# A change to a kernel

A Trainium2 kernel in Tile for eight cores. Each change is traced through the code before it is run; then its result is given, and at the end why.

## The inputs

From the reference program:

~~~python
kernel_name = 'mk_metaformer_d1_conv_nhwc768_r2_e43b19'
~~~

The reference program's inputs, by name, type and shape, before any split over the cores:

~~~text
x: bfloat16 [4, 32, 32, 384]
L0_conv_in_proj_w: bfloat16 [384, 384]
L0_conv_conv_w: bfloat16 [192, 1, 3, 3]
L0_conv_conv_b: bfloat16 [192]
L0_conv_x_proj_w: bfloat16 [4, 56, 192]
L0_conv_dt_projs_w: bfloat16 [4, 192, 24]
L0_conv_dt_projs_b: bfloat16 [4, 192]
L0_conv_A_logs: bfloat16 [768, 16]
L0_conv_Ds: bfloat16 [768]
L0_conv_out_norm_g: bfloat16 [192]
L0_conv_out_norm_b: bfloat16 [192]
L0_conv_out_proj_w: bfloat16 [384, 192]
L0_ffn_Wg: bfloat16 [8, 384]
L0_ffn_bg: bfloat16 [8]
L0_ffn_W1: bfloat16 [8, 469, 384]
L0_ffn_W2: bfloat16 [8, 469, 384]
L0_ffn_W3: bfloat16 [8, 384, 469]
~~~

## The kernel

This version passes the check below. Parts that the changes do not touch are left out, as marked.

~~~python
import numpy as np
import concourse.bass as bass
import concourse.tile as tile
from concourse import mybir
from concourse.libnrt import PhysicalAddress
from concourse.replica_groups import get_dma_mask_from_physical, get_hbm_peer, logical_to_physical_core_id
BF = mybir.dt.bfloat16
F32 = mybir.dt.float32
I32 = mybir.dt.int32
A = mybir.AluOpType
AF = mybir.ActivationFunctionType
AX = mybir.AxisListType
DS = bass.ds
GROUPS = [list(range(8))]
D = 384
DI = 192
N = 16
R = 24
L = 1024
F = 469
E = 8
NBLK = 15
NP = 8
BS = 64
NT = 8
PB = ("core_a", "core_b")
ALL = ("core_a", "core_b", "hbm")
def input_shard_spec():
    return {
        "x": (PB, None, None, None),
        "L0_conv_x_proj_w": ("hbm", None, None),
        "L0_conv_dt_projs_w": ("hbm", None, None),
        "L0_conv_dt_projs_b": ("hbm", None),
        "L0_conv_A_logs": ("hbm", None),
        "L0_conv_Ds": ("hbm",),
        "L0_ffn_W1": (ALL, None, None),
        "L0_ffn_W2": (ALL, None, None),
        "L0_ffn_W3": (ALL, None, None),
    }
def _consts(nc):
    import ml_dtypes
    bf = ml_dtypes.bfloat16
    eye = np.eye(128, dtype=np.float32)
    flip = eye[::-1].copy()
    tri = np.triu(np.ones((128, 128), np.float32), 1)
    i64 = np.tile(np.eye(64, dtype=np.float32), (2, 2))
    io = np.tile(np.arange(128, dtype=np.float32)[None, :], (128, 1))
    blk = np.concatenate([eye, flip, tri, i64, io], axis=1).astype(bf)
    blks = np.arange(NBLK, dtype=np.float32)[None, :]
    pslot = -np.arange(128, dtype=np.float32)[:, None] - 128.0 * np.arange(NP, dtype=np.float32)[None, :]
    bst = np.tile(blks, (128, 1))
    erow = np.tile((8.0 - np.arange(8, dtype=np.float32))[None, :], (128, 1))
    thr = np.tile((BS * np.arange(NT, dtype=np.float32))[None, :], (128, 1))
# ... lines 54 to 56 left out
def _rank_addr(arm, r):
    base = arm.logical - arm.logical % 8
    return PhysicalAddress.from_phys(logical_to_physical_core_id(base + r, arm.node_id_4, trn_type="TRN2"))
def kernel(tc, ins, outs):
    nc = tc.nc
    V, G, S, T, SY = nc.vector, nc.gpsimd, nc.scalar, nc.tensor, nc.sync
    ins = {k: v[tuple(slice(None) for _ in v.shape)] for k, v in ins.items()}
    out = outs[0][:, :, :, :]
    xin = ins["x"].rearrange("b h w d -> (b h w) d")
    pid = nc.partition_id()
    par = pid % 2
    cblk, cmisc = _consts(nc)
    def psview(t, n):
        return t[:].rearrange("p (a b) -> p a b", b=n)
    def gsplit(t):
        return t[:].rearrange("p (q c) -> p c q", c=8)
    import contextlib
    st = contextlib.ExitStack()
    with st:
        P = st.enter_context(tc.sbuf_pool(name="keep", bufs=1))
        PS = st.enter_context(tc.psum_pool(name="ps", bufs=2))
        DR = st.enter_context(tc.tile_pool(name="dr", bufs=1, space=bass.MemoryType.DRAM))
        mid = contextlib.ExitStack()
        M = mid.enter_context(tc.sbuf_pool(name="mid", bufs=1))
        pro = contextlib.ExitStack()
        Q = pro.enter_context(tc.sbuf_pool(name="pro", bufs=1))
        man = contextlib.ExitStack()
        man.enter_context(tc.manual_schedule())
        x_sb = P.tile([128, 8, D], BF, name="x_sb")
        cb = P.tile([128, 640], BF, name="cb")
        wip = Q.tile([128, 3, D], BF, name="wip")
        cwn = Q.tile([128, 2, 9], BF, name="cwn")
        cbias = P.tile([128, 2], BF, name="cbias")
        wx = Q.tile([56, 2, DI], BF, name="wx")
        wdt = Q.tile([128, 2, 2, R], BF, name="wdt")
        alog = P.tile([128, 3, N], BF, name="alog")
        dsb = P.tile([128, 3, 1], BF, name="dsb")
        dtb = P.tile([128, 3, 1], BF, name="dtb")
        msc = P.tile([128, NP + NBLK + 8 + NT], F32, name="msc")
        gbc = P.tile([128, DI], BF, name="gbc")
        bbc = P.tile([128, DI], BF, name="bbc")
        bgb = P.tile([1, E], BF, name="bgb")
        wgn = P.tile([8, D], BF, name="wgn")
        won = P.tile([128, 3, DI], BF, name="won")
        def load_t(q, dst, src2d):
            v = src2d.rearrange("(k d) n -> d k n", k=2)
            q.dma_start(dst[:, 0:2, :], v[0:128])
            q.dma_start(dst[0:64, 2, :], v[128:192, 0])
            q.dma_start(dst[64:128, 2, :], v[128:192, 1])
        S.dma_start(cb[:], cblk[:, :])
        load_t(G, alog, ins["L0_conv_A_logs"])
        G.dma_start(wip[:], ins["L0_conv_in_proj_w"].rearrange("(a p) d -> p a d", p=128))
        for c in range(8):
            (S if c % 2 else SY).dma_start(x_sb[:, c, :], xin[DS((par * (7 - 2 * c) + c) * 128, 128), :])
        scr = P.tile([128, 1], F32, name="scr")
        eps6 = P.tile([128, 1], F32, name="eps6")
        eps5 = P.tile([128, 1], F32, name="eps5")
        wz = Q.tile([128, 512], BF, name="wz")
        V.memset(eps5[:], 1e-5)
        V.memset(eps6[:], 1e-6)
        V.memset(wz[:], 0.0)
        def preload(fn):
            S.activation(scr[:], eps5[:], fn)
        preload(AF.Exp)
        cw_in = ins["L0_conv_conv_w"].rearrange("d a h w -> d (a h w)")
        cbv = ins["L0_conv_conv_b"].unsqueeze(1)
        G.dma_start(cwn[:, 0, :], cw_in[0:128, :])
        G.dma_start(cwn[0:64, 1, :], cw_in[128:192, :])
        G.dma_start(cwn[64:128, 1, :], cw_in[128:192, :])
        SY.dma_start(wx[:], ins["L0_conv_x_proj_w"].rearrange("k c d -> c k d"))
        wdv = ins["L0_conv_dt_projs_w"].rearrange("k d r -> d k r")
        SY.dma_start(wdt[:, :, 0, :], wdv[0:128])
        SY.dma_start(wdt[0:64, :, 1, :], wdv[128:192])
        SY.dma_start(cbias[:, 0:1], cbv[0:128, :])
        SY.dma_start(cbias[0:64, 1:2], cbv[128:192, :])
        SY.dma_start(cbias[64:128, 1:2], cbv[128:192, :])
        load_t(SY, dtb, ins["L0_conv_dt_projs_b"].rearrange("k d -> (k d)").unsqueeze(1))
        load_t(SY, dsb, ins["L0_conv_Ds"].unsqueeze(1))
        SY.dma_start(msc[:], cmisc[:, :])
        SY.dma_start(gbc[:], ins["L0_conv_out_norm_g"].partition_broadcast(128))
        SY.dma_start(bbc[:], ins["L0_conv_out_norm_b"].partition_broadcast(128))
        SY.dma_start(bgb[:], ins["L0_ffn_bg"].unsqueeze(0))
        SY.dma_start(wgn[:], ins["L0_ffn_Wg"][:, :])
        SY.dma_start(won[:], ins["L0_conv_out_proj_w"].rearrange("(a p) d -> p a d", p=128))
        ident, tri, i2 = cb[:, 0:128], cb[:, 256:384], cb[:, 384:512]
        i64, iota = cb[:, 384:448], cb[:, 512:640]
        perm = P.tile([128, 128], BF, name="perm")
        ones = P.tile([128, 128], BF, name="ones")
        onesf = P.tile([128, 128], F32, name="onesf")
        G.memset(ones[:], 1.0)
        G.memset(onesf[:], 1.0)
        WP = 4608
        wall = P.tile([128, E, WP], BF, name="wall")
        wallf = wall[:].rearrange("p e f -> p (e f)")
        xs = [P.tile([128, L], BF, name=f"xs{i}") for i in range(3)]
        dt01 = M.tile([128, 2, L], F32, name="dt01", tag="dt01")
        dt2 = M.tile([128, L], F32, name="dt2")
        dt = [dt01[:, 0, :], dt01[:, 1, :], dt2[:]]
        dtuT = M.tile([128, 3, 8, 128], BF, name="dtuT")
        dgs = [[M.tile([128, 8, 64], BF, name=f"dg{k}_{n}") for n in range(N)] for k in range(2)]
        am = M.tile([128, 3, N], F32, name="am")
        sz = M.tile([128, 4, DI], BF, name="sz")
        wn = M.tile([128, 4, D], BF, name="wn")
        bT = M.tile([128, 2, 8, N], F32, name="bT")
        bTb = M.tile([128, 2, 8, N], BF, name="bTb")
        dsd = M.tile([128, 3, 128], BF, name="dsd")
        gz = P.tile([128, 4, DI], BF, name="gz")
        bz = P.tile([128, 4, DI], BF, name="bz")
        woT0 = P.tile([128, D], BF, name="woT0")
        woT1 = P.tile([64, D], BF, name="woT1")
        wgT = P.tile([128, 3, E], BF, name="wgT")
        yk0 = P.tile([128, 512], BF, name="yk0")
        ys0 = P.tile([128, 512], BF, name="ys0")
        yk1 = P.tile([128, 512], BF, name="yk1")
        ys1 = P.tile([128, 512], BF, name="ys1")
        yr0 = P.tile([128, 512], BF, name="yr0")
        yr1 = P.tile([128, 512], BF, name="yr1")
        cdr = DR.tile([2, N, L], BF, name="cdr")
        LA = 10
        def build_dg(k, n, eng):
            d = dgs[k][n]
            if eng is S:
                for c in range(8):
                    S.mul(d[:, c, :], i64, bT[:, k, c, n:n + 1])
            else:
                eng.tensor_mul(d[:], i64.unsqueeze(1).to_broadcast([128, 8, 64]),
                               bTb[:, k, :, n].unsqueeze(2).to_broadcast([128, 8, 64]))
        dtus = {}
        def mul_dtu(t, eng):
            dtus[t] = M.tile([128, L], BF, name="dtu", tag="dtu")
            eng.tensor_mul(dtus[t][:], dt[t], xs[t][:])
        def trans_dtu(t, cp):
            for g in range(2):
                pt = PS.tile([128, 512], BF, name="ptu", tag="m")
                for c in range(4):
                    T.transpose(pt[:, c * 128:(c + 1) * 128], gsplit(dtus[t])[:, 4 * g + c], ident)
                cp(dtuT[:, t, 4 * g:4 * g + 4, :].rearrange("p c d -> p (c d)"), pt[:])
        with pro:
            W = pro.enter_context(tc.sbuf_pool(name="prow", bufs=2))
            ea = W.tile([128, 3, N], F32, name="ea")
            G.tensor_scalar(ea[:], alog[:], 80.0, None, A.min)
            S.activation(ea[:], ea[:], AF.Exp)
            preload(AF.Sqrt)
            G.tensor_scalar(am[:], ea[:], -1.0, None, A.mult)
            pwz = PS.tile([128, 512], F32, name="pwz", tag="m")
            for i in range(10):
                T.matmul(pwz[:], wz[:, 0:128], wz[:], start=True, stop=True)
            xhp = [Q.tile([128, 34, 34], BF, name="xhp0"), Q.tile([128, 34, 34], BF, name="xhp1")]
            G.memset(xhp[0][:], 0.0)
            G.memset(xhp[1][:], 0.0)
            wxT0 = Q.tile([128, 2, 64], BF, name="wxT0")
            wxT1 = Q.tile([128, 2, 64], BF, name="wxT1")
            G.memset(wxT0[:], 0.0)
            G.memset(wxT1[:], 0.0)
            G.memset(wn[64:128, 3, :], 0.0)
            wiT = Q.tile([128, 3, D], BF, name="wiT")
            wiD = Q.tile([128, 3, 128], BF, name="wiD")
            def wi_prep():
                for kt in range(3):
                    pt = PS.tile([128, 3, 128], BF, name="pt", tag="b")
                    for a in range(3):
                        T.transpose(pt[:, a, :], wip[:, a, kt * 128:(kt + 1) * 128], ident)
                    S.copy(wiT[:, kt, :], pt[:].rearrange("p a b -> p (a b)"))
                    G.tensor_copy(wiD[:, kt, :].rearrange("p (a b) -> p a b", a=2),
                                  wiT[:, kt, 128:192].unsqueeze(1).to_broadcast([128, 2, 64]))
            st6 = Q.tile([128, 8, 6], F32, name="st6")
            mv = Q.tile([128, 8, 2], F32, name="mv")
            rs = Q.tile([128, 8], F32, name="rs")
            xn = Q.tile([128, 8, D], BF, name="xn")
            xnT = Q.tile([128, 3, L], BF, name="xnT")
            cwr = Q.tile([128, 2, 2, 9], BF, name="cwr")
            cws = Q.tile([128, 2, 9], BF, name="cws")
            cds = Q.tile([128, 2, 9, 128], BF, name="cds")
            for t in range(2):
                G.tensor_copy(cwr[:, 0, t, :], cwn[:, t, :])
                G.tensor_copy(cwr[:, 1, t, :], cwn[:, t, ::-1])
            G.tensor_copy(cws[:].rearrange("p a b -> p (a b)"),
                          cwr[:, DS(par, 1), :, :].rearrange("p o a b -> p (o a b)"))
            for t, pat in ((0, ident), (1, i2)):
                G.tensor_mul(cds[:, t], pat.unsqueeze(1).to_broadcast([128, 9, 128]),
                             cws[:, t, :].unsqueeze(2).to_broadcast([128, 9, 128]))
            def norm(q):
                V.reciprocal(rs[:, 2 * q:2 * q + 2], rs[:, 2 * q:2 * q + 2])
                for c in (2 * q, 2 * q + 1):
                    V.tensor_scalar(xn[:, c, :], x_sb[:, c, :], mv[:, c, 0:1], rs[:, c:c + 1],
                                    A.subtract, A.mult)
            def warm(n):
                for _ in range(n):
                    T.matmul(pwz[:, 0:128], wz[:, 0:128], wz[:, 0:128], start=True, stop=True)
            def stat(q):
                qs = slice(2 * q, 2 * q + 2)
                for c in (2 * q, 2 * q + 1):
                    V.bn_stats(st6[:, c, :], x_sb[:, c, :])
                for c in (2 * q, 2 * q + 1):
                    V.bn_aggr(mv[:, c, :], st6[:, c, :])
                S.activation(rs[:, qs], mv[:, qs, 1], AF.Sqrt, bias=eps6[:])
            def xtr(c):
                pt = PS.tile([128, 3, 128], F32, name="ptx", tag="m")
                for kt in range(3):
                    T.matmul(pt[:, kt, :], xn[:, c, kt * 128:(kt + 1) * 128], perm[:], start=True, stop=True)
                (S.copy if c < 5 or c == 6 else V.tensor_copy)(xnT[:, :, c * 128:(c + 1) * 128], pt[:])
            def inproj(m, hf):
                hs = slice(hf * 512, (hf + 1) * 512)
                for kt in range(3):
                    T.matmul(pxh[m][:, hs], wiT[:, kt, 0:128] if m == 0 else wiD[:, kt, :],
                             xnT[:, kt, hs], start=kt == 0, stop=kt == 2)
                (S.copy if m else V.tensor_copy)(
                    xhp[m][:, 1 + 16 * hf:17 + 16 * hf, 1:33],
                    pxh[m][:, hs].rearrange("p (h w) -> p h w", w=32))
            stat(0)
            warm(20)
            wi_prep()
            stat(1)
            V.tensor_copy(perm[:], cb[:, 0:256].rearrange("p (a b) -> p a b", a=2)[:, DS(par, 1), :].rearrange("p a b -> p (a b)"))
            stat(2)
            norm(0)
            warm(8)
            pwd = PS.tile([128, L], BF, name="pwd", tag="b")
            pw, pd = pwd[:, 0:512], pwd[:, 512:1024]
            for k in range(2):
                T.transpose(pw[:, k * 64:k * 64 + 56], wx[:, k, 0:128], ident[0:56, 0:56])
            T.transpose(pw[0:64, 128:184], wx[:, 0, 128:192], ident[0:56, 0:56])
            T.transpose(pw[64:128, 192:248], wx[:, 1, 128:192], ident[0:56, 0:56])
            wdtT = Q.tile([R, 2, DI], BF, name="wdtT")
            for k in range(2):
                T.transpose(pd[0:R, k * DI:k * DI + 128], wdt[:, k, 0, :], ident)
                T.transpose(pd[0:R, k * DI + 128:k * DI + DI], wdt[0:64, k, 1, :], ident[0:64, 0:64])
            warm(6)
            xtr(0)
            xtr(1)
            warm(8)
            stat(3)
            norm(1)
            preload(AF.Silu)
            xtr(2)
            xtr(3)
            warm(8)
            norm(2)
            norm(3)
            xtr(4)
            xtr(5)
            for (d0, d1, s0) in ((0, 24, 0), (32, 48, 40), (48, 64, 24)):
                n = d1 - d0
                V.tensor_copy(wxT0[:, :, d0:d1],
                              pw[:, 0:128].rearrange("p (k c) -> p k c", k=2)[:, :, s0:s0 + n])
                for k in range(2):
                    r = slice(64 * k, 64 * k + 64)
                    V.tensor_copy(wxT1[r, k, d0:d1], pw[r, 128 + k * 64 + s0:128 + k * 64 + s0 + n])
            V.tensor_copy(wdtT[:].rearrange("p a b -> p (a b)"), pd[0:R, 0:2 * DI])
            pxh = {1: PS.tile([128, L], F32, name="pxh1", tag="b")}
            inproj(1, 0)
            xtr(6)
            xtr(7)
            pxh[0] = PS.tile([128, L], F32, name="pxh0", tag="b")
            inproj(1, 1)
            inproj(0, 0)
            inproj(0, 1)
            pc2 = PS.tile([128, L], F32, name="pc2", tag="acc", bufs=1)
            for tp in range(9):
                kh, kw = tp // 3, tp % 3
                for hf in range(2):
                    gr = slice(64 * hf, 64 * hf + 64)
                    T.matmul(pc2[:, hf * 512:(hf + 1) * 512], cds[gr, 1, tp, :],
                             xhp[1][gr, kh + 16 * hf:kh + 16 * hf + 16, kw:kw + 32],
                             start=tp == 0, stop=tp == 8)
            pc = PS.tile([128, L], F32, name="pc", tag="b")
            for hf in range(2):
                for tp in range(9):
                    kh, kw = tp // 3, tp % 3
                    T.matmul(pc[:, hf * 512:(hf + 1) * 512], cds[:, 0, tp, :],
                             xhp[0][:, kh + 16 * hf:kh + 16 * hf + 16, kw:kw + 32],
                             start=tp == 0, stop=tp == 8)
            pz = PS.tile([128, L], F32, name="pz", tag="acc", bufs=1)
            pzv = psview(pz, 256)
            for c in range(4):
                for kt in range(3):
                    T.matmul(pzv[:, c, 0:DI], xnT[:, kt, c * 128:(c + 1) * 128], wiT[:, kt, DI:2 * DI],
                             start=kt == 0, stop=kt == 2)
            S.activation(xs[2][0:64, :], pc2[0:64, :], AF.Silu, bias=cbias[0:64, 1:2])
            S.activation(xs[2][64:128, :].rearrange("p (w h) -> p h w", w=32),
                         pc2[64:128, :].rearrange("p (h w) -> p h w", w=32),
                         AF.Silu, bias=cbias[64:128, 1:2])
            for hf in range(2):
                hs = slice(hf * 512, (hf + 1) * 512)
                S.activation(xs[0][:, hs], pc[:, hs], AF.Silu, bias=cbias[:, 0:1])
                V.tensor_copy(xs[1][:].rearrange("p (w h) -> p w h", w=32)[:, :, 16 * hf:16 * hf + 16],
                              xs[0][:, hs].rearrange("p (h w) -> p w h", w=32))
            S.activation(sz[:], pzv[:, :, 0:DI], AF.Silu)
            preload(AF.Softplus)
            dc = [Q.tile([48, L], BF, name=f"dc{k}") for k in range(2)]
            pdc = {}
            def xproj(k):
                pb = PS.tile([48, L], F32, name="pdc", tag="b")
                kr = slice(64 * k, 64 * k + 64)
                for hf in range(2):
                    hs = slice(hf * 512, (hf + 1) * 512)
                    T.matmul(pb[:, hs], wxT0[:, k, 0:48], xs[k][:, hs], start=True, stop=False)
                    T.matmul(pb[:, hs], wxT1[kr, k, 0:48], xs[2][kr, hs], start=False, stop=True)
                pdc[k] = pb
            def dc_copy(k, cp):
                for hf in range(2):
                    hs = slice(hf * 512, (hf + 1) * 512)
                    cp(dc[k][:, hs], pdc[k][:, hs])
                SY.dma_start(cdr[k, :, :], dc[k][32:48, :])
            def bproj(k):
                pB = PS.tile([128, 512], F32, name="pB", tag="m")
                pBv = pB[:, 0:128].rearrange("p (c n) -> p c n", c=8)
                pB2 = PS.tile([128, 512], F32, name="pB2", tag="m")
                pB2v = pB2[:, 0:128].rearrange("p (c n) -> p c n", c=8)
                kr = slice(64 * k, 64 * k + 64)
                for c in range(8):
                    T.matmul(pBv[:, c, :], gsplit(xs[k])[:, c], wxT0[:, k, 48:64], start=True, stop=True)
                for c in range(8):
                    T.matmul(pB2v[:, c, :], gsplit(xs[2])[kr, c], wxT1[kr, k, 48:64], start=True, stop=True)
                bt1 = W.tile([128, 128], F32, name="bt1")
                V.tensor_copy(bt1[:], pB[:, 0:128])
                V.tensor_add(bT[:, k].rearrange("p c n -> p (c n)"), bt1[:], pB2[:, 0:128])
                G.tensor_copy(bTb[:, k], bT[:, k])
            def dtproj(t):
                pb = PS.tile([128, L], F32, name="pdt", tag="b")
                for hf in range(2):
                    hs = slice(hf * 512, (hf + 1) * 512)
                    if t < 2:
                        T.matmul(pb[:, hs], wdtT[:, t, 0:128], dc[t][0:R, hs], start=True, stop=True)
                    else:
                        T.matmul(pb[0:64, hs], wdtT[:, 0, 128:192], dc[0][0:R, hs], start=True, stop=True)
                        T.matmul(pb[64:128, hs], wdtT[:, 1, 128:192], dc[1][0:R, hs], start=True, stop=True)
                S.activation(dt[t], pb[:], AF.Softplus, bias=dtb[:, t, :])
            xproj(0)
            dc_copy(0, V.tensor_copy)
            xproj(1)
            dtproj(0)
            dc_copy(1, S.copy)
            bproj(0)
            mul_dtu(0, V)
            build_dg(0, 0, V)
            build_dg(0, 1, V)
            for n in range(2, 8):
                build_dg(0, n, G)
            dtproj(1)
            dtproj(2)
            trans_dtu(0, V.tensor_copy)
            bproj(1)
            build_dg(0, 8, G)
        scn = contextlib.ExitStack()
        with scn:
            W = scn.enter_context(tc.sbuf_pool(name="scw", bufs=3, reuse_waits="tile"))
            accs = {}
            def add(t, src, lhs, first, last):
                acc = accs[t // 2]
                for hf in range(2):
                    hs = slice(hf * 512, (hf + 1) * 512)
                    if t != 1:
                        T.matmul(acc[:, hs], lhs, src[:, hs], start=first, stop=last)
                    else:
                        tr = src[:].rearrange("p (w h) -> p h w", w=32)[:, 16 * hf:16 * hf + 16, :]
                        T.matmul(acc[:, hs].rearrange("p (h w) -> p h w", w=32), lhs, tr, start=False, stop=last)
            NQ = 4
            cbts, das, pbs, hcs = {}, {}, {}, {}
            def stage_a(u):
                t, n = divmod(u, N)
                if n % NQ == 0:
                    cbt = W.tile([128, NQ, L], BF, name="cbt", tag="cbt", bufs=2)
                    cbts[u // NQ] = cbt
                    if t < 2:
                        SY.dma_start(cbt[:], cdr[t, n:n + NQ, :].partition_broadcast(128))
                    else:
                        for k in range(2):
                            SY.dma_start(cbt[64 * k:64 * k + 64], cdr[k, n:n + NQ, :].partition_broadcast(64))
                da = W.tile([128, L], F32, name="da", bufs=3)
                das[u] = da
                S.activation(da[:], dt[t], AF.Exp, scale=am[:, t, n:n + 1])
            def stage_b(u):
                t, n = divmod(u, N)
                pb = PS.tile([128, L], F32, name="pbb", tag="b")
                pbs[u] = pb
                for c in range(8):
                    for g in range(2):
                        ls = slice(g * 512 + c, g * 512 + 512, 8)
                        gr = slice(64 * g, 64 * g + 64)
                        if t < 2:
                            T.matmul(pb[:, ls], dtuT[gr, t, c, :], dgs[t][n][gr, c, :], start=True, stop=True)
                        else:
                            for k in range(2):
                                kr = slice(64 * k, 64 * k + 64)
                                T.matmul(pb[kr, ls], dtuT[gr, 2, c, kr], dgs[k][n][gr, c, :],
                                         start=True, stop=True)
            def stage_c(u):
                t, n = divmod(u, N)
                h = W.tile([128, L], BF, name="h", bufs=3)
                V.tensor_tensor_scan(h[:], das[u][:], pbs[u][:], 0.0, A.mult, A.add)
                hc = W.tile([128, L], BF, name="hc", bufs=4)
                hcs[u] = hc
                dve = n in (4, 9, 14) if t < 2 else n == 15
                (V if dve else G).tensor_mul(hc[:], h[:], cbts[u // NQ][:, n % NQ, :])
            def stage_d(u):
                t, n = divmod(u, N)
                if n == 0 and t != 1:
                    accs[t // 2] = PS.tile([128, L], F32, name="acc", tag="acc", bufs=1)
                if n == 0:
                    add(t, xs[t], dsd[:, t, :], t != 1, False)
                add(t, hcs[u], ident, False, n == N - 1 and t > 0)
                if t == 1 and n == N - 1:
                    acc = accs[0]
                    S.copy(yk0[:], acc[:, 0:512])
                    S.copy(ys0[:], acc[:, 512:1024][:, ::-1])
            def prep12(i, key):
                w_ = wn
                SY.dma_start(w_[:, 0:3, :], ins[key][0, 0:384, :].rearrange("(a p) d -> p a d", p=128))
                SY.dma_start(w_[0:85, 3, :], ins[key][0, 384:469, :])
                return w_
            def prep12t(w_, i, kt):
                pt = PS.tile([128, 512], BF, name="ptw", tag="m")
                for a in range(4):
                    T.transpose(pt[:, a * 128:(a + 1) * 128], w_[:, a, kt * 128:(kt + 1) * 128], ident)
                mp = W.tile([128, 512], BF, name="mp", bufs=3)
                S.copy(mp[:], pt[:])
                hold["p"] = (mp, i * 1536 + kt * 512, 512)
            def prep3():
                w_ = wn[:].rearrange("p a d -> p (a d)").rearrange("p (a f) -> p a f", a=3)
                SY.dma_start(w_[:, :, 0:F], ins["L0_ffn_W3"][0].rearrange("(a p) f -> p a f", p=128))
                return w_
            def prep3t(w_, ft):
                pt = PS.tile([128, 512], BF, name="ptw3", tag="m")
                for a in range(3):
                    T.transpose(pt[:, a * 128:(a + 1) * 128], w_[:, a, ft * 128:(ft + 1) * 128], ident)
                mp = W.tile([128, 512], BF, name="mp", bufs=3)
                S.copy(mp[:, 0:D], pt[:, 0:D])
                hold["p"] = (mp, 3072 + ft * D, D)
            wcc = contextlib.ExitStack()
            def open_w():
                hold["cc"] = wcc.enter_context(
                    tc.collective(replica_groups=GROUPS, shared_outs=[wall[:]], sems=1))
                hold["inc"] = 0
            def send_w(last=False):
                mp, c0, cn = hold["p"]
                cc = hold["cc"]
                hold["inc"] += cc.remote_dma_broadcast_einops(
                    wall[:, :, c0:c0 + cn], mp[:, 0:cn], remote_sem=cc.sems[0], repeat="R p f -> S p R f")
                if last:
                    cc.wait_inc(cc.sems[0], hold["inc"], acquire=[wall[:]])
                    wcc.close()
            def tail_w():
                pw2 = PS.tile([128, 512], BF, name="pw2", tag="m")
                for a in range(3):
                    T.transpose(pw2[:, a * 128:(a + 1) * 128], won[:, a, 0:128], ident)
                S.copy(woT0[:], pw2[:, 0:D])
                pw3 = PS.tile([128, 512], BF, name="pw3", tag="m")
                for a in range(3):
                    T.transpose(pw3[0:64, a * 128:(a + 1) * 128], won[:, a, 128:192], ident)
                S.copy(woT1[:], pw3[0:64, 0:D])
                pw4 = PS.tile([128, 512], BF, name="pw4", tag="m")
# ... lines 509 to 512 left out
            extra = {}
            def at(u, fn):
                assert u not in extra
                extra[u] = fn
# ... lines 517 to 537 left out
            def open_y(yr, name):
                hold["yr"] = yr
                hold["y"] = ycc.enter_context(
                    tc.collective(replica_groups=GROUPS, shared_outs=[yr[:]], sems=1, stream=name))
            def send_y(ys):
                cc, yr = hold["y"], hold["yr"]
                inc = 0
                for arm in tc.SwitchCoreId([mybir.EngineType.Pool], n=128):
                    peer = get_hbm_peer(arm.pa)
                    inc = peer.peer_dma_mask.bit_count()
                    cc.remote_dma(yr[:], ys[:], remote_sem=cc.sems[0], pid=peer.peer_pid,
                                  routing_id=peer.peer_routing_id, dma_engine_mask=peer.peer_dma_mask)
                cc.wait_inc(cc.sems[0], inc, acquire=[yr[:]])
                ycc.close()
# ... lines 552 to 554 left out
            NU = 3 * N
# ... lines 556 to 585 left out
        X = st.enter_context(tc.sbuf_pool(name="ffn", bufs=1, reuse_waits="tile"))
        W = st.enter_context(tc.sbuf_pool(name="ffw", bufs=2, reuse_waits="tile"))
        py = PS.tile([128, L], F32, name="py", tag="b")
# ... lines 589 to 597 left out
        s6 = X.tile([128, 8, 6], F32, name="s6")
        mvt = X.tile([128, 8, 2], F32, name="mvt")
        rt = X.tile([128, 8], F32, name="rt")
        nbt = X.tile([128, 8], F32, name="nbt")
        def stats(i0, n, srcs):
            for c in range(n):
                V.bn_stats(s6[:, i0 + c, :], srcs[c])
            for c in range(n):
                V.bn_aggr(mvt[:, i0 + c, :], s6[:, i0 + c, :])
            sl = slice(i0, i0 + n)
            S.activation(rt[:, sl], mvt[:, sl, 1], AF.Sqrt, bias=eps5[:])
        def recip(i0, n):
            sl = slice(i0, i0 + n)
            V.reciprocal(rt[:, sl], rt[:, sl])
            V.scalar_tensor_tensor(nbt[:, sl], mvt[:, sl, 0], -1.0, rt[:, sl], A.mult, A.mult)
        oal = X.tile([128, 4, E, D], BF, name="oal")
        G.memset(oal[:], 0.0)
        yn = X.tile([128, 4, DI], BF, name="yn")
        vv = X.tile([128, 4, DI], BF, name="vv")
        pv = PS.tile([128, L], F32, name="pv", tag="b")
        vT0 = X.tile([128, 512], BF, name="vT0")
        vT1 = X.tile([64, 512], BF, name="vT1")
# ... lines 620 to 627 left out
        for hf in range(2):
# ... lines 629 to 637 left out
        for hf in range(2):
# ... lines 639 to 641 left out
            po = PS.tile([128, 2, 512], F32, name="po", tag="b")
# ... lines 643 to 649 left out
        x1 = X.tile([128, 4, D], F32, name="x1")
        x2 = X.tile([128, 4, D], BF, name="x2")
        x2T = X.tile([128, 3, 512], BF, name="x2T")
        def ln2(hf):
            stats(4 + 2 * hf, 2, [po1[hf][:, c, 0:D] for c in range(2)])
        def x2n(hf):
            recip(4 + 2 * hf, 2)
            for cc_ in range(2):
                c, i = 2 * hf + cc_, 4 + 2 * hf + cc_
                if cc_ == 0:
                    V.tensor_scalar(x2[:, c, :], po1[hf][:, cc_, 0:D], mvt[:, i, 0:1], rt[:, i:i + 1],
                                    A.subtract, A.mult)
                else:
                    S.activation(x2[:, c, :], po1[hf][:, cc_, 0:D], AF.Identity, scale=rt[:, i:i + 1],
                                 bias=nbt[:, i:i + 1])
        pg = PS.tile([128, 512], F32, name="pg", tag="acc", bufs=1)
        for hf in range(2):
            ln2(hf)
        for hf in range(2):
            x2n(hf)
            for cc_ in range(2):
                c = 2 * hf + cc_
                cs = slice(c * 128, (c + 1) * 128)
                pt = PS.tile([128, 3, 128], BF, name="ptx2", tag="m")
# ... lines 674 to 676 left out
        for hf in range(2):
# ... lines 678 to 685 left out
        mx = X.tile([128, 4], F32, name="mx")
        V.tensor_reduce(mx[:], lg, AX.X, A.max)
        eq = X.tile([128, 4, E], F32, name="eq")
# ... lines 689 to 691 left out
        m2 = X.tile([128, 4], F32, name="m2")
        V.tensor_reduce(m2[:], eq[:], AX.X, A.max)
        oh = X.tile([128, 4, E], BF, name="oh")
        V.tensor_tensor(oh[:], eq[:], m2[:].unsqueeze(2).to_broadcast([128, 4, E]), A.is_equal)
        pr = PS.tile([128, 512], F32, name="pr", tag="m")
# ... lines 697 to 703 left out
        nbk = X.tile([128, E, NT], F32, name="nbk")
        V.tensor_tensor(nbk[:], pr[:, 32:40].unsqueeze(2).to_broadcast([128, E, NT]),
                        thr.unsqueeze(1).to_broadcast([128, E, NT]), A.is_gt)
        nb = X.tile([128, E], F32, name="nb")
        V.tensor_reduce(nb[:], nbk[:], AX.X, A.add)
        cum = X.tile([128, E], F32, name="cum")
        V.tensor_tensor_scan(cum[:], onesf[:, 0:E], nb[:], 0.0, A.mult, A.add)
        off = X.tile([128, E], F32, name="off")
        V.tensor_sub(off[:], cum[:], nb[:])
        rk = X.tile([128, 4, E], F32, name="rk")
# ... lines 714 to 716 left out
        pos = X.tile([128, 4], F32, name="pos")
        V.tensor_reduce(pos[:], rk[:], AX.X, A.add)
        order = [NP - 1] + list(range(NP - 1))
        def pmb(j):
            t_ = W.tile([128, 4, 128], BF, name="pm", bufs=3)
            for c in range(4):
                V.tensor_scalar(t_[:, c, :], iota, float(128 * j), pos[:, c:c + 1], A.add, A.is_equal)
            return t_
        pms = {order[0]: pmb(order[0])}
        bst = msc[0:1, NP:NP + NBLK]
        ge = X.tile([1, NBLK, E], F32, name="ge")
        V.tensor_tensor(ge[:], bst.unsqueeze(2).to_broadcast([1, NBLK, E]),
                        cum[0:1, :].unsqueeze(1).to_broadcast([1, NBLK, E]), A.is_ge)
        ef = X.tile([1, NBLK], F32, name="ef")
        V.tensor_reduce(ef[:], ge[:], AX.X, A.add)
        ei = X.tile([1, NBLK], I32, name="ei")
        V.tensor_scalar(ei[:], ef[:], 7.0, None, A.min)
        pms[order[1]] = pmb(order[1])
        dgp = X.tile([128, 4, 128], F32, name="dgp")
        for c in range(4):
            G.tensor_scalar(dgp[:, c, :], ident, pos[:, c:c + 1], None, A.mult)
        osl = X.tile([128, NP, D], BF, name="osl")
        pmT = X.tile([128, NP, 512], BF, name="pmT")
        posb = X.tile([128, 512], F32, name="posb")
        pacc = PS.tile([128, 2, 512], F32, name="pacc", tag="acc", bufs=1)
        xgs, evs, hhs, hts, wst = {}, {}, {}, {}, {}
        def st_w(j):
            e1 = V.value_load(ei[0:1, 2 * j + 1:2 * j + 2], min_val=0, max_val=7)
            w12 = W.tile([128, 3072], BF, name="w12", bufs=2)
            w3 = W.tile([128, 4 * D], BF, name="w3", bufs=3)
            V.tensor_copy(w12[:], wall[:, DS(e1, 1), 0:3072].rearrange("p a b -> p (a b)"))
            e2 = G.value_load(ei[0:1, 2 * j + 1:2 * j + 2], min_val=0, max_val=7)
            G.tensor_copy(w3[:], wall[:, DS(e2, 1), 3072:WP].rearrange("p a b -> p (a b)"))
            wst[j] = (w12, w3)
        def st_g(j):
            pt = PS.tile([128, 3, 128], F32, name="pxg", tag="m")
            for kt in range(3):
                for c in range(4):
                    T.matmul(pt[:, kt, :], x2[:, c, kt * 128:(kt + 1) * 128], pms[j][:, c, :],
                             start=c == 0, stop=c == 3)
            xgs[j] = W.tile([128, 3, 128], BF, name="xg", bufs=2)
            S.copy(xgs[j][:], pt[:])
        def par2(j):
            return order.index(j) % 2
        def rows(j):
            return 64 * min(2, NBLK - 2 * j)
        def st_u(j):
# ... lines 764 to 766 left out
            ph = PS.tile([128, 2, 512], F32, name="ph", tag="b")
# ... lines 768 to 775 left out
            sh = W.tile([128, F], BF, name="sh")
            S.activation(sh[0:n], ph[0:n, 0, 0:F], AF.Silu)
            hhs[j] = W.tile([128, 512], BF, name="hh")
            V.tensor_mul(hhs[j][0:n, 0:F], sh[0:n], ph[0:n, 1, 0:F])
        def st_x(j):
            n = rows(j)
            pt = PS.tile([128, 4, 128], BF, name="phT", tag="m")
            for ft in range(4):
                fn = min(128, F - ft * 128)
                T.transpose(pt[0:fn, ft, 0:n], hhs[j][0:n, ft * 128:ft * 128 + fn], ident[0:n, 0:n])
            hts[j] = W.tile([128, 4, 128], BF, name="hT")
            fl = F - 384
            V.tensor_copy(hts[j][:, 0:3, 0:n], pt[:, 0:3, 0:n])
            S.copy(hts[j][0:fl, 3, 0:n], pt[0:fl, 3, 0:n])
        def st_d(j):
            n = rows(j)
            for ft in range(4):
                fn = min(128, F - ft * 128)
                T.matmul(pacc[0:64, par2(j), 0:D], hts[j][0:fn, ft, 0:64],
                         wallf[0:fn, DS(evs[j] + (3072 + ft * D), D)], start=ft == 0, stop=ft == 3)
                if n > 64:
                    T.matmul(pacc[64:128, par2(j), 0:D], hts[j][0:fn, ft, 64:128],
                             wst[j][1][0:fn, ft * D:(ft + 1) * D], start=ft == 0, stop=ft == 3)
            S.copy(osl[0:n, j, :], pacc[0:n, par2(j), 0:D])
        st_g(order[0])
        for k in range(NP + 2):
# ... lines 802 to 809 left out
            if k == 0:
                ppb = PS.tile([128, 512], F32, name="ppb", tag="m")
# ... lines 812 to 817 left out
            if 0 <= k - 1 < NP:
                j = order[k - 1]
                dis = W.tile([128, 512], F32, name="dis")
                S.activation(dis[:], posb[:], AF.Abs, bias=msc[:, j:j + 1])
                S.activation(pmT[:, j, :], dis[:], AF.Relu, scale=-1.0, bias=1.0)
        om = X.tile([128, 4, D], BF, name="om")
        ov = out.rearrange("b h w d -> (b h w) d").rearrange("(b c p) d -> c p b d", c=8, p=128)
        with tc.collective(replica_groups=GROUPS, shared_outs=[oal[:]], sems=4, stream="out") as cc:
            for c in range(4):
                po = PS.tile([128, 512], F32, name="pof", tag="m")
# ... lines 828 to 849 left out
~~~

## The check

Each version is built for the chip and then run in the instruction-level simulator with its race detector on. The run must end, and the outputs must be finite and agree with the reference within bounds. A version can fail by a data race, a semaphore race, a deadlock, NaN or inf, wrong values, a read of memory that it has not written, or a refusal by the build. The simulator fills memory that was never written with NaN and refuses most reads of bytes that still belong to an earlier tile. Tile gives a tile its slot at its first write; tiles of one tag take their slots in the order in which the code first writes them, while other ready work may be reordered; a deadlock over slots is found when the kernel is built.

## Change 1, to the kernel above

~~~diff
--- before.py
+++ after.py
@@ -106,18 +106,23 @@
         S.dma_start(cb[:], cblk[:, :])
         load_t(G, alog, ins["L0_conv_A_logs"])
         G.dma_start(wip[:], ins["L0_conv_in_proj_w"].rearrange("(a p) d -> p a d", p=128))
+        ea = Q.tile([128, 3, N], F32, name="ea")
+        G.tensor_scalar(ea[:], alog[:], 80.0, None, A.min)
+        scr = P.tile([128, 1], F32, name="scr")
+        eps5 = P.tile([128, 1], F32, name="eps5")
+        eps6 = P.tile([128, 1], F32, name="eps6")
+        def preload(fn):
+            S.activation(scr[:], eps5[:], fn)
+        V.memset(eps5[:], 1e-5)
+        preload(AF.Exp)
         for c in range(8):
-            (S if c % 2 else SY).dma_start(x_sb[:, c, :], xin[DS((par * (7 - 2 * c) + c) * 128, 128), :])
-        scr = P.tile([128, 1], F32, name="scr")
-        eps6 = P.tile([128, 1], F32, name="eps6")
-        eps5 = P.tile([128, 1], F32, name="eps5")
+            (S if c in (4, 6) else SY).dma_start(x_sb[:, c, :], xin[DS((par * (7 - 2 * c) + c) * 128, 128), :])
         wz = Q.tile([128, 512], BF, name="wz")
-        V.memset(eps5[:], 1e-5)
         V.memset(eps6[:], 1e-6)
         V.memset(wz[:], 0.0)
-        def preload(fn):
-            S.activation(scr[:], eps5[:], fn)
-        preload(AF.Exp)
+        xhp = [Q.tile([128, 34, 34], BF, name="xhp0"), Q.tile([128, 34, 34], BF, name="xhp1")]
+        V.memset(xhp[1][:], 0.0)
+        V.memset(xhp[0][:], 0.0)
         cw_in = ins["L0_conv_conv_w"].rearrange("d a h w -> d (a h w)")
         cbv = ins["L0_conv_conv_b"].unsqueeze(1)
         G.dma_start(cwn[:, 0, :], cw_in[0:128, :])
@@ -143,8 +148,6 @@
         perm = P.tile([128, 128], BF, name="perm")
         ones = P.tile([128, 128], BF, name="ones")
         onesf = P.tile([128, 128], F32, name="onesf")
-        G.memset(ones[:], 1.0)
-        G.memset(onesf[:], 1.0)
         WP = 4608
         wall = P.tile([128, E, WP], BF, name="wall")
         wallf = wall[:].rearrange("p e f -> p (e f)")
@@ -193,22 +196,15 @@
                 cp(dtuT[:, t, 4 * g:4 * g + 4, :].rearrange("p c d -> p (c d)"), pt[:])
         with pro:
             W = pro.enter_context(tc.sbuf_pool(name="prow", bufs=2))
-            ea = W.tile([128, 3, N], F32, name="ea")
-            G.tensor_scalar(ea[:], alog[:], 80.0, None, A.min)
             S.activation(ea[:], ea[:], AF.Exp)
             preload(AF.Sqrt)
-            G.tensor_scalar(am[:], ea[:], -1.0, None, A.mult)
-            pwz = PS.tile([128, 512], F32, name="pwz", tag="m")
+            pwd = PS.tile([128, 2 * L], BF, name="pwd", tag="acc", bufs=1)
+            pw, pd = pwd[:, 0:512], pwd[:, 512:1024]
+            pwz = pwd[:, 1024:2048].bitcast(F32)
             for i in range(10):
-                T.matmul(pwz[:], wz[:, 0:128], wz[:], start=True, stop=True)
-            xhp = [Q.tile([128, 34, 34], BF, name="xhp0"), Q.tile([128, 34, 34], BF, name="xhp1")]
-            G.memset(xhp[0][:], 0.0)
-            G.memset(xhp[1][:], 0.0)
+                T.matmul(pwz, wz[:, 0:128], wz[:], start=True, stop=True)
             wxT0 = Q.tile([128, 2, 64], BF, name="wxT0")
             wxT1 = Q.tile([128, 2, 64], BF, name="wxT1")
-            G.memset(wxT0[:], 0.0)
-            G.memset(wxT1[:], 0.0)
-            G.memset(wn[64:128, 3, :], 0.0)
             wiT = Q.tile([128, 3, D], BF, name="wiT")
             wiD = Q.tile([128, 3, 128], BF, name="wiD")
             def wi_prep():
@@ -217,8 +213,8 @@
                     for a in range(3):
                         T.transpose(pt[:, a, :], wip[:, a, kt * 128:(kt + 1) * 128], ident)
                     S.copy(wiT[:, kt, :], pt[:].rearrange("p a b -> p (a b)"))
-                    G.tensor_copy(wiD[:, kt, :].rearrange("p (a b) -> p a b", a=2),
-                                  wiT[:, kt, 128:192].unsqueeze(1).to_broadcast([128, 2, 64]))
+                    S.copy(wiD[:, kt, :].rearrange("p (a b) -> p a b", a=2),
+                           pt[:, 1, 0:64].unsqueeze(1).to_broadcast([128, 2, 64]))
             st6 = Q.tile([128, 8, 6], F32, name="st6")
             mv = Q.tile([128, 8, 2], F32, name="mv")
             rs = Q.tile([128, 8], F32, name="rs")
@@ -232,14 +228,15 @@
                 G.tensor_copy(cwr[:, 1, t, :], cwn[:, t, ::-1])
             G.tensor_copy(cws[:].rearrange("p a b -> p (a b)"),
                           cwr[:, DS(par, 1), :, :].rearrange("p o a b -> p (o a b)"))
-            for t, pat in ((0, ident), (1, i2)):
+            for t, pat in ((1, i2), (0, ident)):
                 G.tensor_mul(cds[:, t], pat.unsqueeze(1).to_broadcast([128, 9, 128]),
                              cws[:, t, :].unsqueeze(2).to_broadcast([128, 9, 128]))
-            def norm(q):
-                V.reciprocal(rs[:, 2 * q:2 * q + 2], rs[:, 2 * q:2 * q + 2])
-                for c in (2 * q, 2 * q + 1):
-                    V.tensor_scalar(xn[:, c, :], x_sb[:, c, :], mv[:, c, 0:1], rs[:, c:c + 1],
-                                    A.subtract, A.mult)
+            G.memset(wxT0[:], 0.0)
+            G.memset(wxT1[:], 0.0)
+            G.tensor_scalar(am[:], ea[:], -1.0, None, A.mult)
+            G.memset(wn[64:128, 3, :], 0.0)
+            G.memset(ones[:], 1.0)
+            G.memset(onesf[:], 1.0)
             def warm(n):
                 for _ in range(n):
                     T.matmul(pwz[:, 0:128], wz[:, 0:128], wz[:, 0:128], start=True, stop=True)
@@ -250,29 +247,48 @@
                 for c in (2 * q, 2 * q + 1):
                     V.bn_aggr(mv[:, c, :], st6[:, c, :])
                 S.activation(rs[:, qs], mv[:, qs, 1], AF.Sqrt, bias=eps6[:])
+            def norm(q):
+                V.reciprocal(rs[:, 2 * q:2 * q + 2], rs[:, 2 * q:2 * q + 2])
+                for c in (2 * q, 2 * q + 1):
+                    V.tensor_scalar(xn[:, c, :], x_sb[:, c, :], mv[:, c, 0:1], rs[:, c:c + 1],
+                                    A.subtract, A.mult)
             def xtr(c):
                 pt = PS.tile([128, 3, 128], F32, name="ptx", tag="m")
                 for kt in range(3):
                     T.matmul(pt[:, kt, :], xn[:, c, kt * 128:(kt + 1) * 128], perm[:], start=True, stop=True)
-                (S.copy if c < 5 or c == 6 else V.tensor_copy)(xnT[:, :, c * 128:(c + 1) * 128], pt[:])
+                S.copy(xnT[:, :, c * 128:(c + 1) * 128], pt[:])
             def inproj(m, hf):
                 hs = slice(hf * 512, (hf + 1) * 512)
                 for kt in range(3):
                     T.matmul(pxh[m][:, hs], wiT[:, kt, 0:128] if m == 0 else wiD[:, kt, :],
                              xnT[:, kt, hs], start=kt == 0, stop=kt == 2)
-                (S.copy if m else V.tensor_copy)(
-                    xhp[m][:, 1 + 16 * hf:17 + 16 * hf, 1:33],
-                    pxh[m][:, hs].rearrange("p (h w) -> p h w", w=32))
+            def xh_copy(m, hf, cp):
+                hs = slice(hf * 512, (hf + 1) * 512)
+                cp(xhp[m][:, 1 + 16 * hf:17 + 16 * hf, 1:33],
+                   pxh[m][:, hs].rearrange("p (h w) -> p h w", w=32))
+            pzs = {}
+            def zproj(q):
+                pzs[q] = PS.tile([128, 2, 256], F32, name="pz", tag="m")
+                for i in range(2):
+                    c = 2 * q + i
+                    for kt in range(3):
+                        T.matmul(pzs[q][:, i, 0:DI], xnT[:, kt, c * 128:(c + 1) * 128], wiT[:, kt, DI:2 * DI],
+                                 start=kt == 0, stop=kt == 2)
+            def zsilu(q):
+                S.activation(sz[:, 2 * q:2 * q + 2, :], pzs[q][:, :, 0:DI], AF.Silu)
+            V.tensor_copy(perm[:], cb[:, 0:256].rearrange("p (a b) -> p a b", a=2)[:, DS(par, 1), :].rearrange("p a b -> p (a b)"))
             stat(0)
+            stat(1)
+            norm(0)
             warm(20)
             wi_prep()
-            stat(1)
-            V.tensor_copy(perm[:], cb[:, 0:256].rearrange("p (a b) -> p a b", a=2)[:, DS(par, 1), :].rearrange("p a b -> p (a b)"))
             stat(2)
-            norm(0)
-            warm(8)
-            pwd = PS.tile([128, L], BF, name="pwd", tag="b")
-            pw, pd = pwd[:, 0:512], pwd[:, 512:1024]
+            norm(1)
+            for c in range(4):
+                xtr(c)
+                warm(4)
+            stat(3)
+            norm(2)
             for k in range(2):
                 T.transpose(pw[:, k * 64:k * 64 + 56], wx[:, k, 0:128], ident[0:56, 0:56])
             T.transpose(pw[0:64, 128:184], wx[:, 0, 128:192], ident[0:56, 0:56])
@@ -281,20 +297,25 @@
             for k in range(2):
                 T.transpose(pd[0:R, k * DI:k * DI + 128], wdt[:, k, 0, :], ident)
                 T.transpose(pd[0:R, k * DI + 128:k * DI + DI], wdt[0:64, k, 1, :], ident[0:64, 0:64])
-            warm(6)
-            xtr(0)
-            xtr(1)
-            warm(8)
-            stat(3)
-            norm(1)
+            norm(3)
             preload(AF.Silu)
-            xtr(2)
-            xtr(3)
-            warm(8)
-            norm(2)
-            norm(3)
+            pxh = {1: PS.tile([128, L], F32, name="pxh1", tag="b"),
+                   0: PS.tile([128, L], F32, name="pxh0", tag="b")}
+            inproj(1, 0)
             xtr(4)
             xtr(5)
+            inproj(0, 0)
+            xtr(6)
+            xtr(7)
+            warm(4)
+            xh_copy(1, 0, V.tensor_copy)
+            xh_copy(0, 0, V.tensor_copy)
+            zproj(0)
+            inproj(1, 1)
+            xh_copy(1, 1, S.copy)
+            inproj(0, 1)
+            xh_copy(0, 1, V.tensor_copy)
+            zproj(1)
             for (d0, d1, s0) in ((0, 24, 0), (32, 48, 40), (48, 64, 24)):
                 n = d1 - d0
                 V.tensor_copy(wxT0[:, :, d0:d1],
@@ -303,14 +324,8 @@
                     r = slice(64 * k, 64 * k + 64)
                     V.tensor_copy(wxT1[r, k, d0:d1], pw[r, 128 + k * 64 + s0:128 + k * 64 + s0 + n])
             V.tensor_copy(wdtT[:].rearrange("p a b -> p (a b)"), pd[0:R, 0:2 * DI])
-            pxh = {1: PS.tile([128, L], F32, name="pxh1", tag="b")}
-            inproj(1, 0)
-            xtr(6)
-            xtr(7)
-            pxh[0] = PS.tile([128, L], F32, name="pxh0", tag="b")
-            inproj(1, 1)
-            inproj(0, 0)
-            inproj(0, 1)
+            zsilu(0)
+            zsilu(1)
             pc2 = PS.tile([128, L], F32, name="pc2", tag="acc", bufs=1)
             for tp in range(9):
                 kh, kw = tp // 3, tp % 3
@@ -319,29 +334,21 @@
                     T.matmul(pc2[:, hf * 512:(hf + 1) * 512], cds[gr, 1, tp, :],
                              xhp[1][gr, kh + 16 * hf:kh + 16 * hf + 16, kw:kw + 32],
                              start=tp == 0, stop=tp == 8)
-            pc = PS.tile([128, L], F32, name="pc", tag="b")
-            for hf in range(2):
-                for tp in range(9):
-                    kh, kw = tp // 3, tp % 3
-                    T.matmul(pc[:, hf * 512:(hf + 1) * 512], cds[:, 0, tp, :],
-                             xhp[0][:, kh + 16 * hf:kh + 16 * hf + 16, kw:kw + 32],
-                             start=tp == 0, stop=tp == 8)
-            pz = PS.tile([128, L], F32, name="pz", tag="acc", bufs=1)
-            pzv = psview(pz, 256)
-            for c in range(4):
-                for kt in range(3):
-                    T.matmul(pzv[:, c, 0:DI], xnT[:, kt, c * 128:(c + 1) * 128], wiT[:, kt, DI:2 * DI],
-                             start=kt == 0, stop=kt == 2)
             S.activation(xs[2][0:64, :], pc2[0:64, :], AF.Silu, bias=cbias[0:64, 1:2])
             S.activation(xs[2][64:128, :].rearrange("p (w h) -> p h w", w=32),
                          pc2[64:128, :].rearrange("p (h w) -> p h w", w=32),
                          AF.Silu, bias=cbias[64:128, 1:2])
             for hf in range(2):
                 hs = slice(hf * 512, (hf + 1) * 512)
-                S.activation(xs[0][:, hs], pc[:, hs], AF.Silu, bias=cbias[:, 0:1])
+                pc = PS.tile([128, 512], F32, name="pc", tag="m")
+                for tp in range(9):
+                    kh, kw = tp // 3, tp % 3
+                    T.matmul(pc[:], cds[:, 0, tp, :],
+                             xhp[0][:, kh + 16 * hf:kh + 16 * hf + 16, kw:kw + 32],
+                             start=tp == 0, stop=tp == 8)
+                S.activation(xs[0][:, hs], pc[:], AF.Silu, bias=cbias[:, 0:1])
                 V.tensor_copy(xs[1][:].rearrange("p (w h) -> p w h", w=32)[:, :, 16 * hf:16 * hf + 16],
                               xs[0][:, hs].rearrange("p (h w) -> p w h", w=32))
-            S.activation(sz[:], pzv[:, :, 0:DI], AF.Silu)
             preload(AF.Softplus)
             dc = [Q.tile([48, L], BF, name=f"dc{k}") for k in range(2)]
             pdc = {}
@@ -350,8 +357,10 @@
                 kr = slice(64 * k, 64 * k + 64)
                 for hf in range(2):
                     hs = slice(hf * 512, (hf + 1) * 512)
-                    T.matmul(pb[:, hs], wxT0[:, k, 0:48], xs[k][:, hs], start=True, stop=False)
-                    T.matmul(pb[:, hs], wxT1[kr, k, 0:48], xs[2][kr, hs], start=False, stop=True)
+                    T.matmul(pb[:, hs], wxT1[kr, k, 0:48], xs[2][kr, hs], start=True, stop=False)
+                for hf in range(2):
+                    hs = slice(hf * 512, (hf + 1) * 512)
+                    T.matmul(pb[:, hs], wxT0[:, k, 0:48], xs[k][:, hs], start=False, stop=True)
                 pdc[k] = pb
             def dc_copy(k, cp):
                 for hf in range(2):
@@ -386,11 +395,11 @@
             dc_copy(0, V.tensor_copy)
             xproj(1)
             dtproj(0)
-            dc_copy(1, S.copy)
+            dc_copy(1, V.tensor_copy)
             bproj(0)
+            build_dg(0, 0, G)
+            build_dg(0, 1, G)
             mul_dtu(0, V)
-            build_dg(0, 0, V)
-            build_dg(0, 1, V)
             for n in range(2, 8):
                 build_dg(0, n, G)
             dtproj(1)
~~~

### Trace

1. The diff, in order.
 - `ea` moves from `W` to `Q`, and its Pool `min` goes ahead of the x loads. `scr`, `eps5`, `eps6`, `preload` also move up.
 - x loads: chunks 4 and 6 on Activation, the rest on SP.
 - `xhp` zeroed by Vector, early.
 - Pool memsets of `ones`, `onesf`, `wxT0`, `wxT1`, `wn` and the `am` product move later.
 - `pwd` becomes `[128, 2*L]` BF, tag "acc". `pwz` is a bitcast view of its second half. The old "m" `pwz` and "b" `pwd` go.
 - `wiD` is copied by Scalar from PSUM `pt`.
 - `cds` order swapped, `norm` moved, all `xtr` copies on Scalar, `xh_copy` split out, `zproj`/`zsilu` in tag "m".
 - Prologue order changed. Both `pxh` tiles in "b".
 - `pc` becomes two one-bank "m" tiles. The "acc" `pz` goes.
 - `xproj` starts with the `wxT1` product. `dc_copy(1)` on Vector. `build_dg(0,0)` and `(0,1)` on Pool.

2. PSUM budget. "m": 2 slots of 2 KiB, 2 banks. "b": 2 slots of 4 KiB, 4 banks. "acc": one slot. `pwd` is 2048 × 2 = 4096 B, 2 banks, equal to `pc2`. Total 8, which fits.

3. Does any `pwd` access cross or share a bank badly? `pw` is bytes 0..1023 and `pd` bytes 1024..2047, both in the first bank. `pwz` is bf16 columns 1024..2047, bytes 2048..4095, which as F32 is exactly 512 columns in the second bank. The 512-column matmul fits, and `warm` slices 0:128 of it. `pwz` lost its `[:]` where it is now a view. Warm matmuls have `start=True`, and clear bits only in the second bank. No later accumulation relies on bits in the first.

4. Are all `pw`/`pd` bytes that are read also written? The reads take `s0:s0+n` of 0:24, 40:56, 24:40, all below 56. Writers fill k*64..k*64+55, then 128..183 on partitions 0:64 and 192..247 on 64:128. The k=1 read starts at 192 on `r`=64:128. `pd[0:R, 0:384]` is filled by four transposes: 0:128, 128:192, 192:320, 320:384. Covered.

5. The "acc" chain: `pwd`, `pc2`, then the scan's `acc`. `pc2` needs the slot, so all `pwd` users must finish: ten initial matmuls, warms, transposes, and Vector's copies to `wxT0`, `wxT1`, `wdtT`. Can those Vector copies wait on something behind `pc2` on TensorE? Ahead of them Vector has `xh_copy(0,1)`, which needs `inproj(0,1)`, issued before `pc2`. The last warm(4) also precedes it. No cycle.

6. The "m" chain: xtr 0..7 alternate slots 0,1,...; xtr(6) slot 0, xtr(7) slot 1, `pz` q=0 slot 0, q=1 slot 1, `pc` hf=0 slot 0, hf=1 slot 1, then `pB`, `pB2`. `zproj(0)` waits for Scalar's copy of xtr(6), and `zproj(1)` for xtr(7). `pc` hf=0 waits for `zsilu(0)`. Scalar reaches it after xtr copies 0..7 and `xh_copy(1,1, S.copy)`, whose `inproj(1,1)` is ahead of `pc` on TensorE. `pc` hf=1 waits for `zsilu(1)`, fed by `zproj(1)`, also ahead. Scalar's two `xs[2]` activations precede `xs[0]` and need `pc2`, earlier again. `pB` waits for the `xs[0]` hf=0 activation. The chain progresses.

7. The "b" chain: three `wi_prep` tiles take 0,1,0; `pxh1` takes 1, `pxh0` takes 0. First writes are `inproj(1,0)` then `inproj(0,0)`, matching the dict order. `xproj(0)` then waits for Scalar's `xh_copy(1,1)` and `xproj(1)` for Vector's `xh_copy(0,1)`. `dtproj(0)` takes pdc0's slot after `dc_copy(0)`, and `dtproj(1)` takes pdc1's after Vector's `dc_copy(1)`. The latter sits ahead of `mul_dtu(0, V)`, which waits for dt[0] from `dtproj(0)`. Nothing closes a loop.

8. Is every `xnT` chunk there for its reader? `inproj(m,0)` reads columns 0:512, chunks 0..3, transposed in the loop with warm(4). `inproj(m,1)` reads 4..7, after xtr(4)..xtr(7). `zproj(0)` reads chunks 0,1 and `zproj(1)` 2,3, the same four as before. xtr(4),(5) need `norm(2)` and xtr(6),(7) need `norm(3)`, both earlier in code.

9. Stats: Vector runs perm, stat0, stat1, norm0, stat2, norm1, stat3, norm2, norm3. Scalar runs sqrt0, sqrt1, six `wi_prep` copies, sqrt2, copies 0..3, sqrt3, then Silu preload. `norm(1)` needs sqrt1, not sqrt2. xtr(2) needs `norm(1)`, which Vector reaches after stat2 without awaiting Scalar beyond sqrt1. `norm(2)` awaits sqrt2, ahead of the xtr copies. Consistent.

10. `wiD`: old source `wiT[:, kt, 128:192]`, the flattened middle block's first 64 columns, is `pt[:, 1, 0:64]`. Values agree. Scalar may read bf16 PSUM at element-aligned addresses (the Trainium skill's PSUM page), and it writes SBUF. Pool would not be allowed there, and is not used.

11. Moved memsets. `wxT0`/`wxT1` are zeroed before Vector's partial copies in program order, so the overwrite direction holds. Columns 24:32 keep zero. `eps5` is written before `preload(AF.Exp)`. `eps6` precedes `stat(0)`. `xhp` borders are zeroed before any `xh_copy`. `am` follows the `ea` Exp. `ones`, `onesf` and `wn` have no printed reader before their new place; the scan's readers come after. `ea` min reads `alog` after its three DMAs, with Tile's waits.

12. `zproj` puts two groups in one bank. Group i=0 finishes its three K steps before i=1's `start`, which clears bits, not data. `zsilu` reads columns 0:192 of each 256 pitch, both written, into `sz[:, 2q:2q+2, :]`. Covers all four.

13. `xproj`: T1 hf=0, T1 hf=1, T0 hf=0, T0 hf=1. The halves are 512 F32 each, in separate banks, so two open groups do not clear each other. M is 48 in both terms, so `start` covers the same quadrants. For k=1 the first term is on rows 64:128 and the second on all rows. Could that be the row-tile collision? The skill measures it for different row tiles of one tiling mode; here 64-row meets full-array. Sum unchanged.

14. Bank overlap between engines: Vector reads `pxh1` half 0 while `inproj(1,1)` writes half 1, different banks. Warm(4) hits `pwd`'s second bank, Vector reads the first. Dependencies cover same-bank pairs.

15. Pool `build_dg` reads `bTb`, which Pool writes in `bproj(0)` on the same partitions, and both calls now stand after it. Operands are SBUF. Space shrinks slightly, since `ea` loses its second buffer.

16. Weighing. `psview` only loses a user, and the x loads still cover c=0..7 once each. `_consts` is partly left out but untouched. The riskiest new access is the shared "acc" slot holding `pwd` under the warm matmuls and weight transposes. It closes because `V.tensor_copy(wdtT...)` and the last warm stand before `pc2`, and nothing they wait for stands behind it. The residual doubt is the bitcast view as a matmul output. The forecast is a pass.

Verdict before the run: it passes the check (chance of passing: 86 in 100).

### Result

The version passed the check.

## Why change 1 passed

A near version produced NaN or inf:

~~~text
concourse.bass_interp.WorkerFailure: Worker process crashed during simulation: 1 (exit code 1), 2 (exit code 1), 3 (exit code 1), 4 (exit code 1), 5 (exit code 1), 6 (exit code 1), 7 (exit code 1), 8 (exit code 1)
Worker 1 raised bass_rust.NonfiniteError: dt.bfloat16@alog_124_set:[[48, 128], [1, 48]]_acted has 4608 nonfinite elements, 75%
(The other workers' errors are in this exception's `raised`, and on stderr.)
~~~

From that version to this one:

~~~diff
--- before.py
+++ after.py
@@ -107,4 +107,6 @@
         load_t(G, alog, ins["L0_conv_A_logs"])
         G.dma_start(wip[:], ins["L0_conv_in_proj_w"].rearrange("(a p) d -> p a d", p=128))
+        ea = Q.tile([128, 3, N], F32, name="ea")
+        G.tensor_scalar(ea[:], alog[:], 80.0, None, A.min)
         scr = P.tile([128, 1], F32, name="scr")
         eps5 = P.tile([128, 1], F32, name="eps5")
@@ -195,6 +197,5 @@
         with pro:
             W = pro.enter_context(tc.sbuf_pool(name="prow", bufs=2))
-            ea = W.tile([128, 3, N], F32, name="ea")
-            S.activation(ea[:], alog[:], AF.Exp)
+            S.activation(ea[:], ea[:], AF.Exp)
             preload(AF.Sqrt)
             pwd = PS.tile([128, 2 * L], BF, name="pwd", tag="acc", bufs=1)
@@ -214,5 +215,5 @@
                     S.copy(wiT[:, kt, :], pt[:].rearrange("p a b -> p (a b)"))
                     S.copy(wiD[:, kt, :].rearrange("p (a b) -> p a b", a=2),
-                           pt[:, 1, 64:128].unsqueeze(1).to_broadcast([128, 2, 64]))
+                           pt[:, 1, 0:64].unsqueeze(1).to_broadcast([128, 2, 64]))
             st6 = Q.tile([128, 8, 6], F32, name="st6")
             mv = Q.tile([128, 8, 2], F32, name="mv")
@@ -233,5 +234,5 @@
             G.memset(wxT0[:], 0.0)
             G.memset(wxT1[:], 0.0)
-            G.tensor_scalar(am[:], ea[:], -1.0, -5e34, A.mult, A.max)
+            G.tensor_scalar(am[:], ea[:], -1.0, None, A.mult)
             G.memset(wn[64:128, 3, :], 0.0)
             G.memset(ones[:], 1.0)
~~~

The place where this most easily breaks is the `A_logs` path that the change moves. The rule comes from the message: an Exp result that is not finite stops the run. The near version ran `S.activation(ea[:], alog[:], AF.Exp)` on raw `alog` and clamped only afterwards, with `G.tensor_scalar(am[:], ea[:], -1.0, -5e34, A.mult, A.max)`. The message names `alog`, pattern `[[48, 128], [1, 48]]`, with 4608 nonfinite elements of 128 × 48 = 6144, which is 75%. The late `A.max` could not help, since the Exp result itself was already nonfinite.

Here `G.tensor_scalar(ea[:], alog[:], 80.0, None, A.min)` comes first, and `S.activation(ea[:], ea[:], AF.Exp)` reads the capped copy. Exp of 80 is about 5.5e34, inside fp32. The tile `ea` in `Q` lives until `am` is computed, and Tile orders the three accesses.

The near version also took `pt[:, 1, 64:128]` for `wiD`. The old source `wiT[:, kt, 128:192]` corresponds to `pt[:, 1, 0:64]`, which this version reads. That difference would likely give wrong values; no run shows it alone.

The moved PSUM tiles hold too: `pwd` gives up the "acc" slot after the `wdtT` copy, which waits for nothing behind `pc2`.

The trace in hindsight. The forecast was right. Steps 5, 6, 7 and 10 decided it: the "acc", "m" and "b" chains and the `wiD` columns.

Step 11 followed `ea` only as a matter of order and never said that the 80.0 cap must precede Exp, the very line the near run tests. The pass settles, for the simulator, step 16's doubt about the bitcast output. Step 13's row-tile question on the chip stays open, not run. Steps 11 and 16 rest partly on left-out lines.

To carry over. When a change moves an activation or its input clamp, check that the clamp still acts on the operand before Exp, because a clamp after it leaves a nonfinite intermediate.
